# A change to a kernel

A Trainium2 kernel in raw Bass. Each change is traced through the code before it is run; then its result is given, and at the end why.

## The inputs

From the reference program:

~~~python
kernel_name = 'mk_recurrent_d1_jaxref_r8_3ca12a'
~~~

The reference program's inputs, by name, type and shape:

~~~text
L0_attn_x: float32 [8, 512, 128]
L0_attn_ln1_w: float32 [128]
L0_attn_ln1_b: float32 [128]
L0_attn_in_proj_w: float32 [644, 128]
L0_attn_conv_w: float32 [384, 4]
L0_attn_conv_b: float32 [384]
L0_attn_dt_bias: float32 [4]
L0_attn_A_log: float32 [4]
L0_attn_D: float32 [4]
L0_attn_norm_w: float32 [256]
L0_attn_out_proj_w: float32 [128, 256]
L0_attn_ln2_w: float32 [128]
L0_attn_ln2_b: float32 [128]
L0_attn_mlp_w1: float32 [512, 128]
L0_attn_mlp_b1: float32 [512]
L0_attn_mlp_w2: float32 [128, 512]
L0_attn_mlp_b2: float32 [128]
L0_ffn_n1_w: float32 [128]
L0_ffn_n2_w: float32 [128]
L0_ffn_wq: float32 [128, 128]
L0_ffn_wk: float32 [128, 128]
L0_ffn_wv: float32 [128, 128]
L0_ffn_wo: float32 [128, 128]
L0_ffn_qn_w: float32 [8]
L0_ffn_kn_w: float32 [8]
L0_ffn_gate_w: float32 [4, 128]
L0_ffn_e0_up: float32 [256, 128]
L0_ffn_e0_down: float32 [128, 256]
L0_ffn_e1_w1: float32 [256, 128]
L0_ffn_e1_w2: float32 [256, 128]
L0_ffn_e1_down: float32 [128, 256]
L0_ffn_e2_l1: float32 [256, 128]
L0_ffn_e2_l2: float32 [256, 256]
L0_ffn_e2_l3: float32 [256, 256]
L0_ffn_e2_l4: float32 [128, 256]
L0_ffn_e3_down: float32 [128, 128]
L0_ffn_e3_up: float32 [256, 128]
L0_ffn_e3_out: float32 [128, 256]
~~~

## The kernel

This version passes the check below. Parts that the changes do not touch are left out, as marked.

~~~python
from contextlib import ExitStack
import concourse.bass as bass
from concourse import mybir
F32 = mybir.dt.float32
F32R = mybir.dt.float32r
BF16 = mybir.dt.bfloat16
ALU = mybir.AluOpType
ACT = mybir.ActivationFunctionType
AX = mybir.AxisListType
P = 128
B, L, D = 8, 512, 128
T = L // P
NH, HP, NS = 4, 64, 64
DI = NH * HP
CONV = DI + 2 * NS
TAPS = 4
AH, HD = 16, 8
G = 4
E = 4
MASKED = 32
OC = D - MASKED
EPS = 1e-5
EPS_RMS = 1.1920929e-07
FMAX = 3.4028234663852886e38
NEG = -1e30
EXP_LN = "natural_log_exp_and_others"
UNIT = ((0, 512),), ((0, 512),), ((0, 384),), ((0, 384),), ((0, 256), (256, 128)), ((0, 256), (256, 128))
UNITS = len(UNIT)
MAX_AT = {e: 3 * UNITS + e for e in range(UNITS)}
LAST_MAX = max(MAX_AT)
TAP_AT = {0: (0, 2), 2: (0, 1), 4: (0, 0), 6: (1, 2), 8: (1, 1), 10: (1, 0)}
WEIGHTS_FROM = 5
SIGMOID_AT = {5: (0, 1, 2), 9: (3, 4)}
JOIN_AT = {11: (0, 1), 15: (2,)}
XN_AT = {3: (0, 1), 4: (2, 3)}
STATS_AT = 11
NORM_AT = (12, 13, 16)
W_COLS = {}
# ... lines 39 to 45 left out
W_TOTAL = _at
W_HEAD = W_COLS["zdt"][1]
V_LN1W, V_LN1B, V_N1W, V_LN2W, V_LN2B, V_N2W = range(6)
V_B1, V_NORM, V_CONVB, V_CONVW, V_DCH = 6, 10, 12, 15, 27
V_TOTAL = 29
R_DTB, R_ALOG, R_QN, R_KN, R_B2 = 0, 4, 8, 16, 24
R_TOTAL = 24 + D
def build(nc, x, weights, vectors, rows, consts, out):
    with ExitStack() as ctx:
        def sb(name, shape, dt=F32):
            return ctx.enter_context(nc.sbuf_tensor("sb_" + name, shape, dt))
        def ps(name, shape, dt=F32):
            return ctx.enter_context(nc.psum_tensor(name, shape, dt))
        per, lead, made = {}, {}, []
        def signal(name, per_round, ahead=0):
            sem = ctx.enter_context(nc.semaphore(name))
            per[sem.name], lead[sem.name] = per_round, ahead
            made.append(sem)
            return sem
        def at(sem, r, k):
            return (r + 2 + lead[sem.name]) * per[sem.name] + k
        W = sb("W", [P, W_TOTAL])
# ... lines 68 to 72 left out
        after = cst[:, 2 * P:3 * P]
        ones = cst[:, 3 * P:4 * P]
        future = cst[:, 4 * P:5 * P]
        before = cst[:, 5 * P:5 * P + 16].rearrange("p (e f) -> p e f", e=E)
# ... lines 77 to 83 left out
        def w(name):
            a, b = W_COLS[name]
            return W[:, a:b]
        def w2(name, n):
            return w(name).rearrange("p (h n) -> p h n", n=n)
# ... lines 89 to 102 left out
        qT = sb("qT", [P, G, L], F32R)
        kT = sb("kT", [P, G, L], F32R)
        va = sb("va", [P, T, AH, 32])
        mx = sb("mx", [P, T, G, 4])
        mhl = sb("mhl", [P, T, G, 4, 2])
        mT = sb("mT", [16, 2, L], F32R)
        pr = sb("pr", [P, 4, 2, L])
        oT = sb("oT", [P, 2, L])
        rden = sb("rden", [P, T, 4])
        ao = sb("ao", [P, T, D])
        aoT = sb("aoT", [P, L])
        xc = sb("xc", [P, 3, L + 3])
        cv = sb("cv", [P, 3, L])
        cm = sb("cm", [P, L])
        xact = sb("xact", [P, 3, L])
        cT = sb("cT", [NS, L])
        zraw = sb("zraw", [P, T, DI + NH])
        zs = zraw[:, :, 0:DI]
        sp = sb("sp", [P, 10, T, NH])
        dt = sb("dt", [P, T, NH])
        dta = sb("dta", [P, T, NH])
        dec = sb("dec", [P, 3, T, NH])
        rs = sb("rs", [P, 2, NH, P])
        es = sb("es", [P, 2, NH, P])
        gm = sb("gm", [P, 2, P])
        wm = sb("wm", [P, 2, NH, P])
        xdt = sb("xdt", [P, 2, DI])
        xw = sb("xw", [P, 2, DI])
        btok = sb("btok", [P, 2, NS])
        hst = sb("hst", [NS, DI])
        hdec = sb("hdec", [NS, DI])
        yc = sb("yc", [P, 2, DI])
        yz = sb("yz", [P, 2, DI])
        junk = sb("junk", [P, 2, DI])
        yss = sb("yss", [P, T])
        ry = sb("ry", [P, 3, T])
        yT = sb("yT", [P, 2, L])
        x1 = sb("x1", [P, T, D])
        x1n = sb("x1n", [P, T, D])
        x1T = sb("x1T", [P, L])
        st2 = sb("st2", [P, T, 6])
        mv2 = sb("mv2", [P, T, 2])
        r2 = sb("r2", [P, 2, T])
        x2 = sb("x2", [P, T, D])
        x2ss = sb("x2ss", [P, T])
# ... lines 148 to 163 left out
        S_all = ps("S", [P, 4, L])
        S = [S_all[:, 2 * i:2 * i + 2, :] for i in range(2)]
        R = [ps(f"R{i}", [P, L]) for i in range(4)]
        def bank(i):
            return S_all[:, i, :]
# ... lines 169 to 172 left out
        xres_loaded = signal("xres_loaded", 16)
        c_moved = signal("c_moved", 16)
        m_moved = [signal(f"m_moved{g}", 4 * 16) for g in range(G)]
        out_stored = signal("out_stored", 16)
# ... lines 177 to 179 left out
        pool_set = signal("pool_set", 0)
# ... lines 181 to 205 left out
        xt_ps = signal("xt_ps", T)
        y_ps = signal("y_ps", T)
        hn_ps = signal("hn_ps", T - 1)
# ... lines 209 to 274 left out
        h_sb = signal("h_sb", 1 + 2 * (T - 2))
# ... lines 276 to 287 left out
        def pair_of_exp(e):
            return e % 2 if e > LAST_MAX else 1
        def cols_of(u):
            return UNIT[u][-1][0] + UNIT[u][-1][1]
        def heads_of(u):
            return (0, 1) if u % 2 == 0 else (2, 3)
        @block.sync
        def _(sp_e):
            for sem in (x_loaded, xres_loaded, c_moved, *m_moved, out_stored):
                sp_e.sem_inc(sem, per[sem.name])
            sp_e.dma_start(xin[:], x[0].rearrange("(t p) c -> p t c", p=P)).then_inc(x_loaded, 16)
            sp_e.dma_start(cst[:], consts).then_inc(c_loaded, 16)
            sp_e.dma_start(vec[:], vectors).then_inc(c_loaded, 16)
            sp_e.dma_start(row[:], rows).then_inc(c_loaded, 16)
            sp_e.dma_start(W[:, 0:W_HEAD], weights[:, 0:W_HEAD]).then_inc(wh_loaded, 16)
            sp_e.dma_start(W[:, W_HEAD:W_TOTAL], weights[:, W_HEAD:W_TOTAL]).then_inc(wt_loaded, 16)
            sp_e.sem_inc(xres_loaded, 16)
            sp_e.sem_inc(out_stored, 16)
            def move_maxima(g):
                for j in range(4):
                    sp_e.dma_start(qT[32 * j + 24:32 * j + 26, g, :].bitcast(F32),
                                   mT[8 * (g % 2) + 2 * j:8 * (g % 2) + 2 * j + 2, g // 2, :].bitcast(F32))\
                        .then_inc(m_moved[g], 16)
            def rnd(r, tail, head, nxt):
                if tail:
                    sp_e.wait_ge(out_stored, at(out_stored, r, 0))
                    sp_e.dma_start(xres[:], x[r].rearrange("(t p) c -> p t c", p=P))\
                        .then_inc(xres_loaded, 16)
                if head:
                    sp_e.wait_ge(mT_sb, at(mT_sb, r, 1))
                    move_maxima(0)
                    move_maxima(1)
                    sp_e.wait_ge(y_ps, at(y_ps, r, 0))
                    sp_e.sem_inc(sp_passed, 1)
                    sp_e.wait_ge(conv_sb, at(conv_sb, r, 1))
                    sp_e.dma_start(cT[:], xact[NS:2 * NS, 2, :]).then_inc(c_moved, 16)
                    sp_e.wait_ge(xn_sb, at(xn_sb, r, 1))
                    sp_e.sem_inc(sp_passed, 1)
                    sp_e.wait_ge(xab_sb, at(xab_sb, r, 0))
                    sp_e.dma_start(xin[:], x[nxt].rearrange("(t p) c -> p t c", p=P))\
                        .then_inc(x_loaded, 16)
                    sp_e.wait_ge(mT_sb, at(mT_sb, r, 2))
                    move_maxima(2)
                    move_maxima(3)
                if tail and head:
                    sp_e.wait_ge(og_sb, at(og_sb, r, 3))
                    sp_e.dma_start(out[r].rearrange("(t p) c -> p t c", p=P), xres[:])\
                        .then_inc(out_stored, 16)
            rnd(-1, False, True, 1)
            with sp_e.Fori(0, B - 2) as r:
                rnd(r, True, True, r + 2)
            rnd(B - 2, True, True, B - 1)
            rnd(B - 1, True, False, None)
            for t in range(T):
                sp_e.wait_ge(last_join, 2 * t + 2)
                sp_e.dma_start(out[B - 1, t * P:(t + 1) * P, :], xres[:, t, :]).then_inc(last_stored, 16)
            sp_e.wait_ge(out_stored, at(out_stored, B - 1, 0))
            sp_e.wait_ge(last_stored, 16 * T)
        @block.tensor
        def _(pe):
            def mm(o, lhsT, rhs, start=True, stop=True):
                return pe.matmul(o, lhsT, rhs, start=start, stop=stop, skip_group_check=True)
            def transposes(o, src):
                for t in range(T):
                    i = pe.transpose(o[:, t * P:(t + 1) * P], src(t), ident)
                return i
            def prep_a(r):
                pe.wait_ge(xab_sb, at(xab_sb, r, 1))
                pe.wait_ge(seg_sb, at(seg_sb, r, T))
                transposes(R[1], lambda t: xa[:, t, :]).then_inc(xaT_ps, 1)
            def max_scores_of_four(r, g, part):
# ... lines 359 to 365 left out
                for j in range(4):
                    mm(bank(j)[:, first:ends].rearrange("p (i n) -> p i n", n=P), identb[:],
                       maskb[:].unsqueeze(1).broadcast_to([P, (ends - first) // P, P]), True, False)
                for at_col, n in blocks:
# ... lines 370 to 375 left out
            def mask_scores(r, m):
                u = m % UNITS
                first, ends = UNIT[u][0][1] - P, cols_of(u)
                if m == 3 * UNITS:
                    pe.wait_ge(dec_sb, at(dec_sb, r, 1))
                else:
                    pe.wait_ge(mx_sb, at(mx_sb, r, m))
                for b in range(2):
                    mm(S[0][:, b, first:ends].rearrange("p (i n) -> p i n", n=P), identb[:],
                       maskb[:].unsqueeze(1).broadcast_to([P, (ends - first) // P, P]), True, False)
            def max_scores(r, m):
                g, u = m // UNITS, m % UNITS
                for at_col, n in UNIT[u]:
                    i = n // P - 1
                    for b in range(2):
                        j = 32 * heads_of(u + 1)[b]
                        o = mm(S[0][:, b, at_col:at_col + n], qT[j:j + 32, g, i * P:(i + 1) * P],
                               kT[j:j + 32, g, 0:n], False, True)
                o.then_inc(s_ps, 1)
            def turn_maxima(r, pair, o):
                pe.wait_ge(mhl_sb, at(mhl_sb, r, 4 * pair + 4))
                if pair:
                    pe.wait_ge(seg_sb, at(seg_sb, r, 2))
                for t in range(T):
                    i = pe.transpose(o[0:16, t * P:(t + 1) * P],
                                     mhl[:, t, 2 * pair:2 * pair + 2].rearrange("p g j x -> p (g j x)"), ident)
                i.then_inc(mT_ps, 1)
# ... lines 403 to 420 left out
            def weigh_values(r, e):
# ... lines 422 to 429 left out
                for at_col, n in UNIT[u]:
                    i = T - n // P
                    for j in range(4):
                        o = mm(R[0][32 * j:32 * j + 32, i * P:L], va[:, i, 4 * g + j, :],
                               pr[:, (e + j // 2) % 4, j % 2, at_col:at_col + n], i == 0, i == T - 1)
                o.then_inc(pv_ps, 2)
            def turn_values(r, g):
                pe.wait_ge(oT_sb, at(oT_sb, r, g + 1))
                pe.wait_ge(yz_sb, at(yz_sb, r, g + 1))
                for t in range(T):
                    i = pe.transpose(R[3][:, t * P:(t + 1) * P], oT[:, g % 2, t * P:(t + 1) * P], ident)
                i.then_inc(ot_ps, 1)
            def cumulate(r):
                pe.wait_ge(dt_sb, at(dt_sb, r, 15))
                pe.wait_ge(mx_sb, at(mx_sb, r, 3 * UNITS))
                flat = dta[:].rearrange("p c h -> p (c h)")
                for n, lhs in enumerate((upto, after, ones)):
                    i = mm(S[0][:, 0, 16 * n:16 * n + 16], lhs, flat)
                i.then_inc(cum_ps, 1)
            def segments(r, c):
                pe.wait_ge(rs_sb, at(rs_sb, r, c + 1))
                if c == 0:
                    pe.wait_ge(moe_sb, at(moe_sb, r, 4 * E))
                elif c == 1:
                    pe.wait_ge(h_sb, at(h_sb, r, 1))
                else:
                    pe.wait_ge(h_sb, at(h_sb, r, 2 * c - 1))
                mm(R[1][:, :], after, rs[:, c % 2].rearrange("p h t -> p (h t)")).then_inc(seg_ps, 1)
            def scan_inputs(r, c):
                s = slice(c * P, (c + 1) * P)
                pe.wait_ge(conv_sb, at(conv_sb, r, 1))
                pe.wait_ge(c_moved, at(c_moved, r, 16))
                if c == 0:
                    pe.wait_ge(moe_sb, at(moe_sb, r, E))
                else:
                    pe.wait_ge(yT_sb, at(yT_sb, r, c))
                for n in range(3):
                    pe.transpose(R[2][:, n * P:(n + 1) * P], xact[:, n, s], ident)
                mm(R[2][:, 3 * P:4 * P], xact[0:NS, 2, s], cT[:, s]).then_inc(xt_ps, 1)
            def scan_outputs(r, c):
                s = slice(c * P, (c + 1) * P)
                pe.wait_ge(wm_sb, at(wm_sb, r, c + 1))
                pe.wait_ge(xdt_sb, at(xdt_sb, r, c + 1))
                if c == 0:
                    pe.wait_ge(moe_sb, at(moe_sb, r, 2 * E))
                else:
                    pe.wait_ge(h_sb, at(h_sb, r, 2 * c - 1))
                    pe.wait_ge(ao_sb, at(ao_sb, r, 2 * c))
                    mm(R[3][:, DI:2 * DI], cT[:, s], hst[:], True, False)
                for n in range(2):
                    mm(R[3][:, n * P:(n + 1) * P], xact[:, n, s], diag_d[:, n, :], c == 0 and n == 0, False)
                for h in range(NH):
                    i = mm(R[3][:, h * HP:(h + 1) * HP], wm[:, c % 2, h, :],
                           xdt[:, c % 2, h * HP:(h + 1) * HP], False, True)
                i.then_inc(y_ps, 1)
            def new_state(r, c):
                pe.wait_ge(xw_sb, at(xw_sb, r, c + 1))
                pe.wait_ge(gm_sb, at(gm_sb, r, c + 1))
                pe.wait_ge(seg_sb, at(seg_sb, r, c + 1))
                if c == 1:
                    pe.wait_ge(mT_sb, at(mT_sb, r, 2))
                mm(R[1][0:NS, 0:DI], btok[:, c % 2, :], xw[:, c % 2, :]).then_inc(hn_ps, 1)
            def turn_y(r, c):
                pe.wait_ge(yz_sb, at(yz_sb, r, c + 1))
                pe.wait_ge(gm_sb, at(gm_sb, r, c + 1))
                for n in range(2):
                    i = pe.transpose(R[2][:, n * P:(n + 1) * P], yz[:, c % 2, n * P:(n + 1) * P], ident)
                i.then_inc(yT_ps, 1)
            def ring_free(r, k):
                if k == 0:
                    pe.wait_ge(xfT_sb, at(xfT_sb, r, 1))
                elif k == 1:
                    pe.wait_ge(x1T_sb, at(x1T_sb, r, 1))
                elif k == 2:
                    pe.wait_ge(gate_sb, at(gate_sb, r, 1))
                elif k == 3:
                    pe.wait_ge(x2_sb, at(x2_sb, r, 2))
# ... lines 507 to 518 left out
            def up(r, k, name, n, src, ins=None):
                ring_free(r, k)
                if ins is not None:
                    pe.wait_ge(act_up, at(act_up, r, ins))
                if len(src) == 1:
                    lhs = [w(name)[:, n * P:(n + 1) * P]]
                else:
                    lhs = [w2(name, 256)[:, kk, n * P:(n + 1) * P] for kk in range(2)]
                for kk, (a, b) in enumerate(zip(lhs, src)):
                    i = mm(R[k % 4][:, :], a, b, kk == 0, kk == len(src) - 1)
                i.then_inc(up_ps, 1)
            def experts_down(r, t, head):
                ring_free(r, 22 + t)
                if t == 0:
                    pe.wait_ge(act_up, at(act_up, r, 17))
                    pe.wait_ge(h1_sb, at(h1_sb, r, 2))
                for e, (h, name) in enumerate(((h0, "e0d"), (h1, "e1d"), (h2c, "e2d"), (h3b, "e3d"))):
                    for n in range(2):
                        i = mm(R[(22 + t) % 4][:, e * OC:(e + 1) * OC], h[:, n, t * P:(t + 1) * P],
                               w2(name, OC)[:, n, :], n == 0, n == 1)
                i.then_inc(moe_ps, 1)
            def project_x(r, n):
                pe.wait_ge(qkv_sb, at(qkv_sb, r, n + 1))
                mm(bank(n), w("x")[:, n * P:(n + 1) * P], xaT[:]).then_inc(xbc_ps, 1)
            def project_z(r, n):
                t = (3, 0, 1, 2)[n]
                if n == 0:
                    pe.wait_ge(qkv_sb, at(qkv_sb, r, T))
                else:
                    pe.wait_ge(xc_sb, at(xc_sb, r, n))
                mm(bank(t)[:, 0:DI + NH], xaT[:, t * P:(t + 1) * P], w("zdt")).then_inc(z_ps, 1)
            def stage_b(r, tail, head):
                if tail:
# ... lines 552 to 562 left out
                if head:
                    pe.wait_ge(xbT_sb, at(xbT_sb, r, 0))
                    pe.wait_ge(p_sb, at(p_sb, r, 0))
                    for t in range(T):
                        mm(bank(t)[:, 0:3 * D], xbT[:, t * P:(t + 1) * P], w("qkv")).then_inc(qkv_ps, 1)
                if tail:
                    pe.wait_ge(ao3_sb, at(ao3_sb, r, 2))
# ... lines 570 to 613 left out
                def m_group(g, part):
                    if head:
                        max_scores_of_four(r, g, part)
# ... lines 617 to 652 left out
                if tail:
                    if head:
                        ring_free(r, 19)
                    else:
                        pe.wait_ge(act_up, at(act_up, r, 12))
                    mm(R[19 % 4][:, :], w("e1b")[:, P:2 * P], xfT[:]).then_inc(up_ps, 1)
                m_group(2, 2)
                if tail:
# ... lines 661 to 684 left out
            def stage_a(r):
                scan_inputs(r, 0)
                for e in range(G * UNITS):
                    g, u = e // UNITS, e % UNITS
                    if e > 1:
                        if e in MAX_AT:
                            mask_scores(r, MAX_AT[e])
                        exp_scores(r, e)
                        if e in MAX_AT:
                            max_scores(r, MAX_AT[e])
                    if u == 0 and g > 0:
                        turn_y(r, g - 1)
                    if u == 1 and g > 0:
                        weigh_values(r, e - 3)
                        segments(r, g)
                        scan_inputs(r, g)
                    if e == 2:
                        segments(r, 0)
                    if u == 3:
                        weigh_values(r, e - 3)
                        if g >= 1:
                            turn_values(r, g - 1)
                    if u == 4:
                        scan_outputs(r, g)
                    if u == 5:
                        if g < T - 1:
                            new_state(r, g)
                        weigh_values(r, e - 3)
                    if (g, u) == (1, 2):
                        turn_maxima(r, 1, R[1])
                    if (g, u) == (3, 3):
                        prep_a(r)
                turn_y(r, T - 1)
                weigh_values(r, G * UNITS - 2)
            for sem in pe_sems:
                pe.sem_inc(sem, per[sem.name])
            for sem in (op_ps, ot3_ps, aoT_ps, wo_ps, xfT_ps, x1T_ps, gate_ps, up_ps, mlp_ps, moe_ps):
                pe.sem_inc(sem, per[sem.name])
            pe.wait_ge(c_loaded, 48)
            pe.wait_ge(pool_set, 8)
            pe.wait_ge(dve_set, 7)
            pe.wait_ge(xab_sb, at(xab_sb, -2, 1))
            transposes(R[1], lambda t: xa[:, t, :]).then_inc(xaT_ps, 1)
            pe.wait_ge(wh_loaded, 16)
            stage_b(-1, False, True)
            stage_a(-1)
            pe.wait_ge(wt_loaded, 16)
            with pe.Fori(0, B - 1) as r:
                stage_b(r, True, True)
                stage_a(r)
            stage_b(B - 1, True, False)
        @block.scalar
        def _(act):
            def evac_qkv(r):
                act.wait_ge(rn_sb, at(rn_sb, r, 0))
                act.wait_ge(lo_sb, at(lo_sb, r, 0))
                act.wait_ge(pv_ps, at(pv_ps, r, 0))
                for t in range(T):
                    act.wait_ge(qkv_ps, at(qkv_ps, r, t + 1))
                    act.activation(qk[:, t].rearrange("p a h d -> p (a h d)"), bank(t)[:, 0:2 * D], ACT.Copy,
                                   scale=ratio[:, t:t + 1])
                    act.activation(va[:, t, :, 0:HD],
                                   bank(t)[:, 2 * D:3 * D].rearrange("p (h d) -> p h d", h=AH),
                                   ACT.Copy, scale=ratio[:, t:t + 1]).then_inc(qkv_sb, 1)
            def evac_maxima(r, pair, o):
                act.wait_ge(mT_ps, at(mT_ps, r, pair + 1))
                for g in (2 * pair, 2 * pair + 1):
                    act.wait_ge(m_moved[g], at(m_moved[g], r, 0))
                act.activation(mT[:, pair, :], o[0:16, :], ACT.Copy).then_inc(mT_sb, 1)
            def evac_values(r, g):
                act.wait_ge(pv_ps, at(pv_ps, r, UNITS * (g + 1)))
                if g == 1:
                    act.wait_ge(ot3_ps, at(ot3_ps, r, 1))
                else:
                    act.wait_ge(ot_ps, at(ot_ps, r, g - 1 if g else 0))
                act.activation(oT[:, g % 2, :], R[0][:, :], ACT.Copy).then_inc(oT_sb, 1)
            def evac_y(r, c):
                act.wait_ge(yT_ps, at(yT_ps, r, c + 1))
                act.wait_ge(op_ps, at(op_ps, r, 1))
                for n in range(2):
                    i = act.activation(yT[:, n, c * P:(c + 1) * P], R[2][:, n * P:(n + 1) * P], ACT.Copy,
                                       scale=vec[:, V_NORM + n:V_NORM + n + 1])
                i.then_inc(yT_sb, 1)
            def evac_a(r):
                act.wait_ge(xaT_ps, at(xaT_ps, r, 1))
                act.wait_ge(z_ps, at(z_ps, r, T))
                act.activation(xaT[:], R[1][:, :], ACT.Identity, bias=vec[:, V_LN1B:V_LN1B + 1],
                               scale=vec[:, V_LN1W:V_LN1W + 1]).then_inc(xaT_sb, 1)
            def evac_b(r):
                act.wait_ge(qkv_ps, at(qkv_ps, r, T))
                act.activation(xbT[:], R[1][:, :], ACT.Copy,
                               scale=vec[:, V_N1W:V_N1W + 1]).then_inc(xbT_sb, 1)
            def hidden(r, k, dst, func, bias=0.0):
                act.wait_ge(up_ps, at(up_ps, r, k + 1 if k < 15 else k))
                act.activation(dst, R[k % 4][:, :], func, bias=bias).then_inc(act_up, 1)
            def inverse_root(r, src, steps, sig, scale, which):
                act.activation(steps[:, 0, :], src, ACT.Ln, scale=scale,
                               bias=eps[:, which:which + 1]).then_inc(sig, 1)
                act.wait_ge(sig, at(sig, r, 1))
                act.activation(steps[:, 1, :], steps[:, 0, :], ACT.Exp, scale=-0.5).then_inc(sig, 1)
            def evac_xc(r, n):
                act.wait_ge(xbc_ps, at(xbc_ps, r, n + 1))
                act.activation(xc[:, n, 3:L + 3], bank(n), ACT.Copy).then_inc(xc_sb, 1)
            def evac_z(r, n):
                t = (3, 0, 1, 2)[n]
                act.wait_ge(z_ps, at(z_ps, r, n + 1))
                act.activation(zraw[:, t, :], bank(t)[:, 0:DI + NH], ACT.Copy).then_inc(z_sb, 1)
            def stage_b(r, tail, head):
                if tail:
# ... lines 794 to 880 left out
                if head:
# ... lines 882 to 884 left out
                    act.wait_ge(y_ps, at(y_ps, r, 0))
                    act.wait_ge(c_moved, at(c_moved, r, 0))
                    act.activation(xact[:], cv[:], ACT.Silu).then_inc(conv_sb, 1)
                if tail:
                    act.wait_ge(h1_sb, at(h1_sb, r, 0))
# ... lines 890 to 896 left out
            def exponentiate(r, e):
                act.wait_ge(e_ps, at(e_ps, r, e + 1))
                act.wait_ge(pv_ps, at(pv_ps, r, e - 3))
                n = cols_of(e % UNITS)
                act.activation(pr[:, e % 4, :, 0:n], S[pair_of_exp(e)][:, :, 0:n], ACT.Exp).then_inc(p_sb, 1)
            def negative_exp(r):
                act.wait_ge(moe_sb, at(moe_sb, r, T * E))
                act.wait_ge(og_sb, at(og_sb, r, 0))
                act.activation(gs[:], x2[:], ACT.Exp, scale=-1.0).then_inc(gs_sb, 1)
            def square_y(r, c):
                act.wait_ge(yz_sb, at(yz_sb, r, c + 1))
                act.wait_ge(ry_sb, at(ry_sb, r, 1))
                act.wait_ge(yss_sb, at(yss_sb, r, c - 1))
                act.wait_ge(x2ss_sb, at(x2ss_sb, r, 1))
                act.activation(junk[:, c % 2, :], yz[:, c % 2, :], ACT.Square,
                               accum_out=yss[:, c:c + 1]).then_inc(yss_sb, 1)
            def stage_a(r, tail):
                act.preload_act_table_set(EXP_LN)
                act.wait_ge(cum_ps, at(cum_ps, r, 1))
                act.wait_ge(h_sb, at(h_sb, r, 0))
                act.wait_ge(yc_sb, at(yc_sb, r, 0))
                act.wait_ge(xw_sb, at(xw_sb, r, 0))
                act.activation(dec[:].rearrange("p a c h -> p (a c h)"), S[0][:, 0, 0:48],
                               ACT.Exp).then_inc(dec_sb, 1)
                for e in range(G * UNITS):
                    g, u = e // UNITS, e % UNITS
                    exponentiate(r, e)
                    if u == 0 and g > 0:
                        evac_y(r, g - 1)
                    if u == 1 and g > 0:
                        evac_values(r, g - 1)
                    if u == (2 if g == 0 else 1):
                        act.wait_ge(seg_ps, at(seg_ps, r, g + 1))
                        act.wait_ge(wm_sb, at(wm_sb, r, g - 1))
                        act.activation(es[:, g % 2].rearrange("p h t -> p (h t)"), R[1][:, :],
                                       ACT.Exp).then_inc(seg_sb, 1)
                    if u == 1 and g > 0:
                        square_y(r, g - 1)
                    if (g, u) == (1, 2):
                        evac_maxima(r, 1, R[1])
                    if e == 3 and tail:
                        negative_exp(r)
                    if (g, u) == (3, 3):
                        evac_a(r)
                        evac_b(r)
                evac_y(r, T - 1)
                square_y(r, T - 1)
                evac_values(r, G - 1)
# ... lines 945 to 948 left out
            act.wait_ge(c_loaded, 48)
            act.wait_ge(pool_set, 3)
            act.preload_act_table_set(EXP_LN)
            act.activation(neg_a[:], row[:, R_ALOG:R_ALOG + NH], ACT.Exp).then_inc(act_set, 1)
# ... lines 953 to 965 left out
        def _(dve):
            tt, ts, stt = dve.tensor_tensor, dve.tensor_scalar, dve.scalar_tensor_tensor
            def vcol(n):
                return vec[:, n:n + 1]
            def values(r, g, turned, done):
                view = R[3][:, :].rearrange("p (t j x) -> p t j x", t=T, j=4)
                dve.wait_ge(turned, at(turned, r, g + 1 if g < 3 else 1))
                dve.wait_ge(aoT_ps, at(aoT_ps, r, 1 if g < 3 else 0))
                dve.reciprocal(rden[:], view[:, :, :, HD]).then_inc(done, 1)
                dve.wait_ge(done, at(done, r, 2 * g + 1 if g < 3 else 1))
                tt(ao[:, :, 32 * g:32 * g + 32].rearrange("p t (j d) -> p t j d", j=4),
                   view[:, :, :, 0:HD], rden[:].unsqueeze(3).broadcast_to([P, T, 4, HD]),
                   ALU.mult).then_inc(done, 1)
            def maxima(r, m):
                g, u = m // UNITS, m % UNITS
                heads = heads_of(u) if g < 3 else heads_of(u + 1)
                found = S[u % 2 if g < 3 else 0]
                dve.wait_ge(s_ps, at(s_ps, r, m + 1))
                for at_col, n in UNIT[u]:
                    o = dve.tensor_reduce(mx[:, n // P - 1, g, heads[0]:heads[1] + 1],
                                          found[:, :, at_col:at_col + n], AX.X, ALU.max, negate=True)
                o.then_inc(mx_sb, 1)
            def split_maxima(r, g):
                dve.wait_ge(mx_sb, at(mx_sb, r, UNITS * (g + 1)))
                dve.wait_ge(mT_ps, at(mT_ps, r, g // 2 - 1))
                dve.tensor_copy(mhl[:, :, g, :, 0].bitcast(F32R), mx[:, :, g, :]).then_inc(mhl_sb, 1)
                dve.wait_ge(mhl_sb, at(mhl_sb, r, 2 * g + 1))
                tt(mhl[:, :, g, :, 1], mx[:, :, g, :], mhl[:, :, g, :, 0],
                   ALU.subtract).then_inc(mhl_sb, 1)
            def conv_tap(r, n, k):
                if k == TAPS - 2:
                    dve.wait_ge(conv_act, at(conv_act, r, n + 1))
                else:
                    dve.wait_ge(conv_dve, at(conv_dve, r, (TAPS - 1) * n + 2 - k))
                stt(out=cv[:, n], in0=xc[:, n, k:k + L], scalar=vcol(V_CONVW + TAPS * n + k), in1=cv[:, n],
                    op0=ALU.mult, op1=ALU.add).then_inc(conv_dve, 1)
            def stats(r):
                dve.wait_ge(x_loaded, at(x_loaded, r, 16))
                for t in range(T):
                    i = dve.bn_stats(st6[:, t, :], xin[:, t, :])
                i.then_inc(stat_sb, 1)
                dve.wait_ge(stat_sb, at(stat_sb, r, 1))
                dve.sem_inc(dve_passed, 1)
                for t in range(T):
                    i = dve.bn_aggr(mv[:, t, :], st6[:, t, :])
                i.then_inc(stat_sb, 1)
            def norms(r):
                dve.wait_ge(rn_sb, at(rn_sb, r, 8))
                dve.wait_ge(xaT_ps, at(xaT_ps, r, 0))
                for t in range(T):
                    i = ts(xa[:, t, :], xin[:, t, :], mv[:, t, 0:1], lnv[:, 5, t:t + 1],
                           ALU.subtract, ALU.mult)
                i.then_inc(xab_sb, 1)
# ... lines 1019 to 1038 left out
            def gate_weights(r):
                prob = gt[:, 6]
                dve.wait_ge(gexp_sb, at(gexp_sb, r, 1))
                dve.tensor_reduce(g1[:, 1, :], gt[:, 5], AX.X, ALU.add).then_inc(wts_sb, 1)
                yield
                dve.wait_ge(wts_sb, at(wts_sb, r, 1))
# ... lines 1045 to 1061 left out
                dve.wait_ge(wts_sb, at(wts_sb, r, 6))
                tt(gq[:, 0], gq[:, 0], gq[:, 1], ALU.add).then_inc(wts_sb, 1)
                yield
                dve.wait_ge(wts_sb, at(wts_sb, r, 7))
                dve.tensor_reduce(gt[:, 7], gq[:, 0], AX.X, ALU.add).then_inc(wts_sb, 1)
                yield
                dve.wait_ge(wts_sb, at(wts_sb, r, 8))
# ... lines 1069 to 1071 left out
                dve.wait_ge(wts_sb, at(wts_sb, r, 9))
                dve.tensor_reduce(g1[:, 3, :], gt[:, 8], AX.X, ALU.add).then_inc(wts_sb, 1)
                yield
                dve.wait_ge(wts_sb, at(wts_sb, r, 10))
                ts(g1[:, 1, :], g1[:, 3, :], 1e-8, None, ALU.add).then_inc(wts_sb, 1)
                yield
                dve.wait_ge(wts_sb, at(wts_sb, r, 11))
# ... lines 1079 to 1084 left out
            def time_steps(r):
                dve.wait_ge(spe_sb, at(spe_sb, r, 1))
                ts(sp[:, 3], sp[:, 2], 2.0, None, ALU.add).then_inc(dt_sb, 1)
                yield
                dve.wait_ge(dt_sb, at(dt_sb, r, 1))
# ... lines 1090 to 1112 left out
                stt(out=dt[:], in0=sp[:, 8], scalar=2.0, in1=sp[:, 9], op0=ALU.mult,
                    op1=ALU.add).then_inc(dt_sb, 1)
                yield
                dve.wait_ge(dt_sb, at(dt_sb, r, 14))
# ... lines 1117 to 1121 left out
            def stage_b(r, tail, head):
                if tail:
# ... lines 1124 to 1128 left out
                    for t in range(T):
                        stt(out=x1[:, t, :], in0=R[2][:, t * P:(t + 1) * P], scalar=ry[:, 1, t:t + 1],
                            in1=xn[:, t, :], op0=ALU.mult, op1=ALU.add).then_inc(x1_sb, 1)
                if tail:
                    dve.wait_ge(x1_sb, at(x1_sb, r, T))
# ... lines 1134 to 1142 left out
                    tt(x2[:, :, MASKED:D], R[3][:, 0:T * OC].rearrange("p (t c) -> p t c", t=T),
                       xn[:, :, MASKED:D], ALU.add).then_inc(x2_sb, 1)
                    dve.tensor_copy(x2[:, :, 0:MASKED], xn[:, :, 0:MASKED]).then_inc(x2_sb, 1)
                if tail:
# ... lines 1147 to 1152 left out
                if head:
                    dve.wait_ge(sq_sb, at(sq_sb, r, 1))
                    dve.tensor_reduce(rqk[:, 0], sq[:].rearrange("p t a h d -> p (t a h) d"), AX.X,
                                      ALU.add).then_inc(ssqk_sb, 1)
                if tail:
                    dve.wait_ge(r3_sb, at(r3_sb, r, 2))
# ... lines 1159 to 1193 left out
                if head:
                    dve.wait_ge(z_sb, at(z_sb, r, T))
                    tt(sp[:, 0], zraw[:, :, DI:DI + NH],
                       row[:, R_DTB:R_DTB + NH].unsqueeze(1).broadcast_to([P, T, NH]),
                       ALU.add).then_inc(spa_sb, 1)
                    dve.wait_ge(spa_sb, at(spa_sb, r, 1))
                    stt(out=sp[:, 1], in0=sp[:, 0], scalar=-1.0, in1=sp[:, 0], op0=ALU.mult,
# ... lines 1201 to 1227 left out
                if tail:
# ... lines 1229 to 1235 left out
                    tt(x1[:], R[0][:, :].rearrange("p (t c) -> p t c", t=T), x1[:],
                       ALU.add).then_inc(sv_sb, 1)
                for t in range(T):
                    if tail:
                        dve.wait_ge(moe_ps, at(moe_ps, r, t + 1))
                        for e in range(E):
# ... lines 1242 to 1245 left out
                            stt(out=x2[:, t, MASKED:D], in0=R[(22 + t) % 4][:, e * OC:(e + 1) * OC],
                                scalar=wts[:, t, e:e + 1], in1=x2[:, t, MASKED:D],
                                op0=ALU.mult, op1=ALU.add).then_inc(moe_sb, 1)
                    if head and t < 2:
                        maxima(r, MAX_AT[t])
            def sigmoid(r, step):
                if step == 0:
                    dve.wait_ge(gs_sb, at(gs_sb, r, 1))
                    ts(gs[:], gs[:], 1.0, None, ALU.add).then_inc(gr_sb, 1)
                else:
                    dve.wait_ge(gr_sb, at(gr_sb, r, 1))
                    dve.reciprocal(gs[:, step - 1, :], gs[:, step - 1, :]).then_inc(gr_sb, 1)
            def join(r, step):
                if step == 0:
                    dve.wait_ge(gr_sb, at(gr_sb, r, 1 + T))
                    tt(gs[:], x2[:], gs[:], ALU.mult).then_inc(og_sb, 1)
                elif step == 1:
                    dve.wait_ge(sv_sb, at(sv_sb, r, 1))
                    dve.wait_ge(og_sb, at(og_sb, r, 1))
                    tt(gs[:], x1[:], gs[:], ALU.mult).then_inc(og_sb, 1)
                else:
                    dve.wait_ge(og_sb, at(og_sb, r, 2))
                    dve.wait_ge(xres_loaded, at(xres_loaded, r, 16))
                    tt(xres[:], gs[:], xres[:], ALU.add).then_inc(og_sb, 1)
            def scan_products(r, c):
                dve.wait_ge(xt_ps, at(xt_ps, r, c + 1))
                dve.wait_ge(y_ps, at(y_ps, r, c - 1))
                dve.wait_ge(xw_sb, at(xw_sb, r, c - 1 if c >= 2 else 0))
                dve.wait_ge(hn_ps, at(hn_ps, r, c - 1 if c >= 2 else 0))
                tt(xdt[:, c % 2, :].rearrange("p (h d) -> p h d", h=NH),
                   R[2][:, 0:DI].rearrange("p (h d) -> p h d", h=NH),
                   dt[:, c, :].unsqueeze(2).broadcast_to([P, NH, HP]), ALU.mult).then_inc(xdt_sb, 1)
                dve.tensor_copy(btok[:, c % 2, :], R[2][:, DI:DI + NS])
                tt(gm[:, c % 2, :], R[2][:, 3 * P:4 * P], upto, ALU.mult).then_inc(gm_sb, 1)
            def scan_weights(r, c):
                dve.wait_ge(seg_sb, at(seg_sb, r, c + 1))
                dve.wait_ge(gm_sb, at(gm_sb, r, c + 1))
                dve.wait_ge(y_ps, at(y_ps, r, c - 1))
                tt(wm[:, c % 2], es[:, c % 2], gm[:, c % 2, :].unsqueeze(1).broadcast_to([P, NH, P]),
                   ALU.mult).then_inc(wm_sb, 1)
            def scan_combine(r, c):
                dve.wait_ge(y_ps, at(y_ps, r, c + 1))
                dve.wait_ge(zs_sb, at(zs_sb, r, 1))
                dve.wait_ge(yT_ps, at(yT_ps, r, c - 1))
                dve.wait_ge(yss_sb, at(yss_sb, r, c - 1))
                if c == 0:
                    y = R[3][:, 0:DI]
                else:
                    tt(yc[:, 0, :].rearrange("p (h d) -> p h d", h=NH),
                       R[3][:, DI:2 * DI].rearrange("p (h d) -> p h d", h=NH),
                       dec[:, 0, c, :].unsqueeze(2).broadcast_to([P, NH, HP]), ALU.mult)\
                        .then_inc(yc_sb, 1)
                    dve.wait_ge(yc_sb, at(yc_sb, r, 2 * c - 1))
                    tt(yc[:, 1, :], R[3][:, 0:DI], yc[:, 0, :], ALU.add).then_inc(yc_sb, 1)
                    dve.wait_ge(yc_sb, at(yc_sb, r, 2 * c))
                    y = yc[:, 1, :]
                tt(yz[:, c % 2, :], y, zraw[:, c, 0:DI], ALU.mult).then_inc(yz_sb, 1)
            def scan_state(r, c):
                dve.wait_ge(hn_ps, at(hn_ps, r, c + 1))
                if c == 0:
                    dve.tensor_copy(hst[:], R[1][0:NS, 0:DI]).then_inc(h_sb, 1)
                else:
                    tt(hdec[:].rearrange("p (h d) -> p h d", h=NH),
                       hst[:].rearrange("p (h d) -> p h d", h=NH),
                       dec[0:NS, 2, c, :].unsqueeze(2).broadcast_to([NS, NH, HP]),
                       ALU.mult).then_inc(h_sb, 1)
                    dve.wait_ge(h_sb, at(h_sb, r, 2 * c))
                    tt(hst[:], R[1][0:NS, 0:DI], hdec[:], ALU.add).then_inc(h_sb, 1)
            def stage_a(r, tail):
                dve.wait_ge(rn_sb, at(rn_sb, r, 0))
                for e in range(G * UNITS):
                    g, u = e // UNITS, e % UNITS
                    if u == 5:
                        scan_combine(r, g)
                    if e in MAX_AT and e > 1:
                        maxima(r, MAX_AT[e])
                        if MAX_AT[e] % UNITS == UNITS - 1:
                            split_maxima(r, MAX_AT[e] // UNITS)
                    if u == 1:
                        scan_products(r, g)
                    if u == 2:
                        scan_weights(r, g)
                    if u == 3 and g >= 1:
                        values(r, g - 1, ot_ps, ao_sb)
                    if u == 5 and g < T - 1:
                        scan_state(r, g)
                    for t in XN_AT.get(e, ()):
                        i = ts(xn[:, t, :], xin[:, t, :], mv[:, t, 0:1], lnv[:, 1, t:t + 1],
                               ALU.subtract, ALU.mult)
                        if t == T - 1:
                            i.then_inc(xn_sb, 1)
                    if e == STATS_AT:
                        stats(r)
                    if tail:
                        for step in SIGMOID_AT.get(e, ()):
                            sigmoid(r, step)
                        for step in JOIN_AT.get(e, ()):
                            join(r, step)
                    if e == NORM_AT[-1] + 1:
                        norms(r)
# ... lines 1346 to 1370 left out
            for t in range(T):
                dve.wait_ge(last_silu, t + 1)
                tt(gs[:, t, :], x1[:, t, :], gs[:, t, :], ALU.mult).then_inc(last_join, 1)
                dve.wait_ge(last_join, 2 * t + 1)
                tt(xres[:, t, :], gs[:, t, :], xres[:, t, :], ALU.add).then_inc(last_join, 1)
        @block.gpsimd
        def _(pool):
            tt, ts = pool.tensor_tensor, pool.tensor_scalar
            def first_norms(r, step):
                var = mv[:, :, 1]
                if step == 0:
                    pool.wait_ge(stat_sb, at(stat_sb, r, 2))
                    pool.wait_ge(xn_sb, at(xn_sb, r, 1))
                    pool.wait_ge(xab_sb, at(xab_sb, r, 0))
                    pool.sem_inc(pool_passed, 1)
                    ts(lnv[:, 0, :], var, 1.0, EPS, ALU.mult, ALU.add).then_inc(rn_sb, 1)
                    pool.wait_ge(rn_sb, at(rn_sb, r, 1))
                    tt(lnv[:, 1, :], lnv[:, 0, :], minus_half[:, 0:T], ALU.pow).then_inc(rn_sb, 1)
                elif step == 1:
                    pool.wait_ge(rn_sb, at(rn_sb, r, 2))
                    tt(lnv[:, 2, :], lnv[:, 1, :], lnv[:, 1, :], ALU.mult).then_inc(rn_sb, 1)
                    pool.wait_ge(rn_sb, at(rn_sb, r, 3))
                    tt(lnv[:, 3, :], lnv[:, 2, :], var, ALU.mult).then_inc(rn_sb, 1)
                    pool.wait_ge(rn_sb, at(rn_sb, r, 4))
                    pool.sem_inc(pool_passed, 1)
                    ts(lnv[:, 4, :], lnv[:, 3, :], 1.0, EPS, ALU.mult, ALU.add).then_inc(rn_sb, 1)
                    ts(lnv[:, 5, :], lnv[:, 3, :], 1.0, EPS_RMS, ALU.mult, ALU.add).then_inc(rn_sb, 1)
                else:
                    pool.wait_ge(rn_sb, at(rn_sb, r, 6))
                    tt(lnv[:, 6:8, :].rearrange("p a t -> p (a t)"),
                       lnv[:, 4:6, :].rearrange("p a t -> p (a t)"), minus_half[:],
                       ALU.pow).then_inc(rn_sb, 1)
                    pool.wait_ge(rn_sb, at(rn_sb, r, 7))
                    pool.sem_inc(pool_passed, 1)
                    pool.wait_ge(qkv_sb, at(qkv_sb, r, T))
                    tt(lnv[:, 5, :], lnv[:, 6, :], lnv[:, 1, :], ALU.mult).then_inc(rn_sb, 1)
                    tt(lnv[:, 0, :], lnv[:, 7, :], lnv[:, 6, :], ALU.mult).then_inc(rn_sb, 1)
                    pool.wait_ge(rn_sb, at(rn_sb, r, 9))
                    tt(ratio[:], lnv[:, 0, :], lnv[:, 4, :], ALU.mult).then_inc(rn_sb, 1)
            def stage_b(r, tail, head):
                if head:
# ... lines 1412 to 1418 left out
                    ts(cv[:, n], xc[:, n, 3:3 + L], vec[:, V_CONVW + 4 * n + 3:V_CONVW + 4 * n + 4],
                       vec[:, V_CONVB + n:V_CONVB + n + 1], ALU.mult, ALU.add).then_inc(conv_pool, 1)
                    for i, k in enumerate((2, 1, 0)):
                        tap = V_CONVW + 4 * n + k
# ... lines 1423 to 1425 left out
                        ts(cm[:], xc[:, n, k:k + L], vec[:, tap:tap + 1], 0.0, ALU.mult,
                           ALU.add).then_inc(conv_pool, 1)
                        pool.wait_ge(conv_pool, at(conv_pool, r, 2 * i + 2))
                        tt(cv[:, n], cv[:, n], cm[:], ALU.add).then_inc(conv_pool, 1)
                if tail:
                    pool.wait_ge(x1n_sb, at(x1n_sb, r, 1))
                    tt(x1[:], x1[:], row[:, R_B2:R_B2 + D].unsqueeze(1).broadcast_to([P, T, D]),
                       ALU.add).then_inc(x1b_sb, 1)
            def decays(r, c, tail):
                pool.wait_ge(dt_sb, at(dt_sb, r, 15))
                if c == 0 and tail:
                    pool.wait_ge(up_ps, at(up_ps, r, 11))
                pool.wait_ge(seg_ps, at(seg_ps, r, c - 1))
                tt(rs[:, c % 2], upto.unsqueeze(1).broadcast_to([P, NH, P]),
                   dta[:, c, :].unsqueeze(2).broadcast_to([P, NH, P]), ALU.mult).then_inc(rs_sb, 1)
            def stage_a(r, tail):
                decays(r, 0, tail)
                for e in range(G * UNITS):
                    g, u = e // UNITS, e % UNITS
                    pool.wait_ge(p_sb, at(p_sb, r, e + 1))
                    pool.sem_inc(pool_passed, 1)
                    keep = pr[:, e % 4, :, 0:cols_of(u)]
                    pattern = [[0, 2], [1, P]]
                    if len(UNIT[u]) == 2:
                        keep = pr[:, e % 4].rearrange("p b (i n) -> p b i n", n=2 * P)[:, :, :, 0:P]
                        pattern = [[0, 2], [0, 2], [1, P]]
                    else:
                        keep = keep[:, :, 0:P]
                    pool.affine_select(out=keep, in_=keep, compare_op=ALU.is_ge, fill=0.0, base=0,
                                       pattern=pattern, channel_multiplier=-1)\
                        .then_inc(pm_sb, 1)
                    if u == 2 and g < T - 1:
                        pool.wait_ge(xdt_sb, at(xdt_sb, r, g + 1))
                        pool.wait_ge(dec_sb, at(dec_sb, r, 1))
                        pool.wait_ge(hn_ps, at(hn_ps, r, g - 1 if g >= 2 else 0))
                        tt(xw[:, g % 2, :].rearrange("p (h d) -> p h d", h=NH),
                           xdt[:, g % 2, :].rearrange("p (h d) -> p h d", h=NH),
                           dec[:, 1, g, :].unsqueeze(2).broadcast_to([P, NH, HP]),
                           ALU.mult).then_inc(xw_sb, 1)
                    if u == 3 and g < T - 1:
                        decays(r, g + 1, tail)
                    if e in NORM_AT:
                        first_norms(r, NORM_AT.index(e))
            for sem in pool_sems:
                pool.sem_inc(sem, per[sem.name])
            for sem in (x1b_sb,):
                pool.sem_inc(sem, per[sem.name])
            pool.memset(minus_half[:], -0.5).then_inc(pool_set, 1)
            pool.memset(eps[:, 0:1], EPS).then_inc(pool_set, 1)
            pool.memset(eps[:, 1:2], EPS_RMS).then_inc(pool_set, 1)
            pool.memset(va[:], 0.0).then_inc(pool_set, 1)
            pool.memset(tokqk[:], 0.0).then_inc(pool_set, 1)
            pool.memset(xc[:, :, 0:3], 0.0).then_inc(pool_set, 1)
            for step in range(3):
                first_norms(-2, step)
            pool.wait_ge(pool_set, 5)
            pool.memset(va[:, :, :, HD:HD + 1], 1.0).then_inc(pool_set, 1)
            pool.memset(tokqk[:, :, 1, :, 3 * HD:3 * HD + 2], 1.0).then_inc(pool_set, 1)
            pool.wait_ge(c_loaded, 48)
            stage_b(-1, False, True)
            stage_a(-1, False)
            with pool.Fori(0, B - 1) as r:
                stage_b(r, True, True)
                stage_a(r, True)
            stage_b(B - 1, True, False)
def kernel(**inputs):
    import numpy as np
    import concourse.bacc as bacc
    from concourse.bass_utils import run_bass_kernel_spmd
    a = {k.removeprefix("L0_"): np.asarray(v) for k, v in inputs.items()}
    f32 = np.float32
    def halves(m, n):
        return np.concatenate([m[i * P:(i + 1) * P] for i in range(n)], axis=1)
    proj = a["attn_in_proj_w"].T
    blocks = {
        "qkv": np.concatenate([a["ffn_wq"].T, a["ffn_wk"].T, a["ffn_wv"].T], axis=1),
        "x": proj[:, DI:DI + CONV],
        "zdt": np.concatenate([proj[:, 0:DI], proj[:, DI + CONV:]], axis=1),
        "wo": a["ffn_wo"].T[:, MASKED:],
        "op": halves(a["attn_out_proj_w"].T, 2),
# ... lines 1506 to 1522 left out
    def cols(v, n=1):
        return v.reshape(n, P).T
# ... lines 1525 to 1530 left out
    at = np.arange(P)
# ... lines 1532 to 1538 left out
    aps = [nc.dram_tensor(n, v.shape, mybir.dt.from_np(v.dtype), kind="ExternalInput").ap()
           for n, v in arrays.items()]
    out = nc.dram_tensor("out", (B, L, D), F32, kind="ExternalOutput").ap()
# ... lines 1542 to 1545 left out
~~~

## The check

Each version is built for the chip and then run in the instruction-level simulator with its race detector on. The run must end, and the outputs must be finite and agree with the reference within bounds. A version can fail by a data race, a semaphore race, a deadlock, NaN or inf, wrong values, a read of memory that it has not written, or a refusal by the build. The simulator fills memory that was never written with NaN and refuses most reads of bytes that still belong to an earlier tile.

## Change 1, to the kernel above

~~~diff
--- before.py
+++ after.py
@@ -115,7 +115,7 @@
         cv = sb("cv", [P, 3, L])
         cm = sb("cm", [P, L])
         xact = sb("xact", [P, 3, L])
-        cT = sb("cT", [NS, L])
+        cT = sb("cT", [P, L])
         zraw = sb("zraw", [P, T, DI + NH])
         zs = zraw[:, :, 0:DI]
         sp = sb("sp", [P, 10, T, NH])
@@ -128,8 +128,8 @@
         wm = sb("wm", [P, 2, NH, P])
         xdt = sb("xdt", [P, 2, DI])
         xw = sb("xw", [P, 2, DI])
-        btok = sb("btok", [P, 2, NS])
-        hst = sb("hst", [NS, DI])
+        btok = sb("btok", [P, 2, P])
+        hst = sb("hst", [P, DI])
         hdec = sb("hdec", [NS, DI])
         yc = sb("yc", [P, 2, DI])
         yz = sb("yz", [P, 2, DI])
@@ -320,7 +320,7 @@
                     sp_e.wait_ge(y_ps, at(y_ps, r, 0))
                     sp_e.sem_inc(sp_passed, 1)
                     sp_e.wait_ge(conv_sb, at(conv_sb, r, 1))
-                    sp_e.dma_start(cT[:], xact[NS:2 * NS, 2, :]).then_inc(c_moved, 16)
+                    sp_e.dma_start(cT[0:NS, :], xact[NS:2 * NS, 2, :]).then_inc(c_moved, 16)
                     sp_e.wait_ge(xn_sb, at(xn_sb, r, 1))
                     sp_e.sem_inc(sp_passed, 1)
                     sp_e.wait_ge(xab_sb, at(xab_sb, r, 0))
@@ -465,7 +465,7 @@
                     pe.wait_ge(yT_sb, at(yT_sb, r, c))
                 for n in range(3):
                     pe.transpose(R[2][:, n * P:(n + 1) * P], xact[:, n, s], ident)
-                mm(R[2][:, 3 * P:4 * P], xact[0:NS, 2, s], cT[:, s]).then_inc(xt_ps, 1)
+                mm(R[2][:, 3 * P:4 * P], xact[:, 2, s], cT[:, s]).then_inc(xt_ps, 1)
             def scan_outputs(r, c):
                 s = slice(c * P, (c + 1) * P)
                 pe.wait_ge(wm_sb, at(wm_sb, r, c + 1))
@@ -488,7 +488,7 @@
                 pe.wait_ge(seg_sb, at(seg_sb, r, c + 1))
                 if c == 1:
                     pe.wait_ge(mT_sb, at(mT_sb, r, 2))
-                mm(R[1][0:NS, 0:DI], btok[:, c % 2, :], xw[:, c % 2, :]).then_inc(hn_ps, 1)
+                mm(R[1][:, 0:DI], btok[:, c % 2, :], xw[:, c % 2, :]).then_inc(hn_ps, 1)
             def turn_y(r, c):
                 pe.wait_ge(yz_sb, at(yz_sb, r, c + 1))
                 pe.wait_ge(gm_sb, at(gm_sb, r, c + 1))
@@ -721,7 +721,7 @@
             for sem in (op_ps, ot3_ps, aoT_ps, wo_ps, xfT_ps, x1T_ps, gate_ps, up_ps, mlp_ps, moe_ps):
                 pe.sem_inc(sem, per[sem.name])
             pe.wait_ge(c_loaded, 48)
-            pe.wait_ge(pool_set, 8)
+            pe.wait_ge(pool_set, 11)
             pe.wait_ge(dve_set, 7)
             pe.wait_ge(xab_sb, at(xab_sb, -2, 1))
             transposes(R[1], lambda t: xa[:, t, :]).then_inc(xaT_ps, 1)
@@ -1275,7 +1275,7 @@
                 tt(xdt[:, c % 2, :].rearrange("p (h d) -> p h d", h=NH),
                    R[2][:, 0:DI].rearrange("p (h d) -> p h d", h=NH),
                    dt[:, c, :].unsqueeze(2).broadcast_to([P, NH, HP]), ALU.mult).then_inc(xdt_sb, 1)
-                dve.tensor_copy(btok[:, c % 2, :], R[2][:, DI:DI + NS])
+                dve.tensor_copy(btok[:, c % 2, 0:NS], R[2][:, DI:DI + NS])
                 tt(gm[:, c % 2, :], R[2][:, 3 * P:4 * P], upto, ALU.mult).then_inc(gm_sb, 1)
             def scan_weights(r, c):
                 dve.wait_ge(seg_sb, at(seg_sb, r, c + 1))
@@ -1303,14 +1303,14 @@
             def scan_state(r, c):
                 dve.wait_ge(hn_ps, at(hn_ps, r, c + 1))
                 if c == 0:
-                    dve.tensor_copy(hst[:], R[1][0:NS, 0:DI]).then_inc(h_sb, 1)
+                    dve.tensor_copy(hst[0:NS, :], R[1][0:NS, 0:DI]).then_inc(h_sb, 1)
                 else:
                     tt(hdec[:].rearrange("p (h d) -> p h d", h=NH),
-                       hst[:].rearrange("p (h d) -> p h d", h=NH),
+                       hst[0:NS, :].rearrange("p (h d) -> p h d", h=NH),
                        dec[0:NS, 2, c, :].unsqueeze(2).broadcast_to([NS, NH, HP]),
                        ALU.mult).then_inc(h_sb, 1)
                     dve.wait_ge(h_sb, at(h_sb, r, 2 * c))
-                    tt(hst[:], R[1][0:NS, 0:DI], hdec[:], ALU.add).then_inc(h_sb, 1)
+                    tt(hst[0:NS, :], R[1][0:NS, 0:DI], hdec[:], ALU.add).then_inc(h_sb, 1)
             def stage_a(r, tail):
                 dve.wait_ge(rn_sb, at(rn_sb, r, 0))
                 for e in range(G * UNITS):
@@ -1476,6 +1476,9 @@
             pool.memset(va[:], 0.0).then_inc(pool_set, 1)
             pool.memset(tokqk[:], 0.0).then_inc(pool_set, 1)
             pool.memset(xc[:, :, 0:3], 0.0).then_inc(pool_set, 1)
+            pool.memset(cT[:], 0.0).then_inc(pool_set, 1)
+            pool.memset(hst[:], 0.0).then_inc(pool_set, 1)
+            pool.memset(btok[:], 0.0).then_inc(pool_set, 1)
             for step in range(3):
                 first_norms(-2, step)
             pool.wait_ge(pool_set, 5)
~~~

### Trace

1. The hunks, in order.
- `cT` grows from [64, 512] to [128, 512].
- `btok` grows to [128, 2, 128], `hst` to [128, 256].
- The SP DMA now writes `cT[0:NS, :]`, semaphore `c_moved` unchanged.
- The `scan_inputs` matmul contracts over 128 partitions: `xact[:, 2, s]` with `cT[:, s]`, into `R[2][:, 384:512]`.
- The `new_state` matmul writes `R[1][:, 0:DI]` on 128 partitions.
- The PE prologue wait on `pool_set` goes from 8 to 11.
- VectorE writes `btok[:, c % 2, 0:NS]` and reads and writes `hst[0:NS, :]`.
- Three Pool memsets zero `cT`, `hst`, `btok`, each incrementing `pool_set`, placed before `first_norms(-2, step)` and `pool.wait_ge(pool_set, 5)`.
- Unchanged but affected: `mm(R[3][:, DI:2 * DI], cT[:, s], hst[:], True, False)` now has K = 128.

2. Space. Partition counts do not alter bytes per partition for `cT` (2048) or `hst` (1024). `btok` goes from 2·64·4 = 512 to 1024 bytes, 512 more. `W_TOTAL` and several tensors are left out, so the total cannot be formed.

3. Shapes and legality. `scan_inputs`: lhsT [128, 128], rhs [128, 128], output [128, 128]. `scan_outputs`: lhsT [128, 128], rhs [128, 256], output [128, 256]. `new_state`: lhsT `btok[:, c % 2, :]` [128, 128], rhs [128, 256], output 128 partitions × 256 fp32, inside one bank, starting at partition 0. The memsets target SBUF, which GpSimd can write. All legal.

4. Values. `scan_inputs` sums over partitions 0–63 as before, plus partitions 64–127 of `xact[:, 2, s]` times `cT[64:128]`, which is zero. `xact[:]` is written whole by the Silu, so those factors are finite and the added terms are 0. `scan_outputs` for c = 1, 2, 3 adds 0·0 terms. `new_state` for c = 0, 1, 2 yields rows 0–63 as before and rows 64–127 zero, since `btok` columns 64–127 are zero. No later instruction writes the padded parts: the DMA, the `btok` copy and `scan_state` all stop at `NS`. The zeros last for every round.

5. `pool_set` count. Pool increments in issue order: `minus_half` 1, `eps` 2 and 3, `va` 4, `tokqk` 5, `xc` 6, `cT` 7, `hst` 8, `btok` 9, `va` ones 10, `tokqk` ones 11. The old total was 6 + 2 = 8, matching the old PE wait. The new total is 11, matching the new wait, so PE waits for every memset. No deadlock arises there.

6. The smaller waits: `act.wait_ge(pool_set, 3)` and `pool.wait_ge(pool_set, 5)`. Can different increments meet them now? The Trainium skill, GPSIMD Engine Reference, states that every core receives each instruction and that an instruction completes only when all eight cores are done; core k runs its share of N before N+1. Each core issues its shares in order, and memsets 7–9 come after 6 on every core. Only Pool increments `pool_set`, and the added increments sit after positions 3 and 5, so the third and fifth increments remain the second `eps` memset and the `tokqk` memset. Any VectorE wait on `pool_set` would lie in lines 953–965 or 1346–1370, which are left out. A wait for 7 or 8 there would now be met earlier; the printed lines show none.

7. Neighbours on Pool. The memsets touch only `cT`, `hst`, `btok`. The next instructions, in `first_norms`, touch `lnv`, `mv`, `minus_half`, `ratio`. There is no overlap with the new three.

8. Is the `cT` memset ordered before the first DMA into `cT[0:NS, :]`? SP never waits on `pool_set`. In `rnd(-1, False, True, 1)` it waits `mT_sb` at `at(mT_sb, -1, 1)` before `move_maxima(0)`, and the `cT` DMA is issued later on the same queue. `mT_sb` is incremented by `evac_maxima`, which waits `mT_ps`; `mT_ps` is incremented by the PE transposes in `turn_maxima`. Every PE compute instruction follows `pe.wait_ge(pool_set, 11)`. The wait asks for one increment beyond the preload of round −1, so a real `turn_maxima(-1, 0, ...)` must have completed. The chain is memset → `pool_set` 11 → PE → `mT_ps` → ACT → `mT_sb` → SP → DMA. The pair-0 call sites lie in the omitted parts of `stage_b`, but the printed functions are the producers of those semaphores. The write-after-write is ordered.

9. First VectorE write of `btok`. `scan_products(-1, 0)` waits `xt_ps` at `at(xt_ps, -1, 1)` = 1·4 + 1 = 5; the preload of one round is 4, so it needs the `scan_inputs` matmul, which is after the wait for 11. Ordered. PE reads `btok` in `new_state` after `gm_sb`, whose increment follows the copy on VectorE, as before the change.

10. First VectorE write of `hst`. `scan_state(-1, 0)` waits `hn_ps` at 1·3 + 1 = 4, one beyond the preload of 3, met by `new_state(-1, 0)` on PE. The memset is again behind `pool_set` 11. PE reads of the padded rows follow the same wait directly.

11. The wider write into bank `R[1]`, partitions 64–127, columns 0–255. Who else touches those quadrants?
- `segments(r, c)` writes all of `R[1]`; ACT reads it into `es` and increments `seg_sb`. `new_state` waits `seg_sb` at c + 1: 1 for c = 0, 2 for c = 1, 3 for c = 2. That ACT read covers all 128 partitions, so it is complete.
- `turn_maxima(r, 1, R[1])` at (1, 2) writes partitions 0–15; `evac_maxima` reads them; `new_state` for c = 1 waits `mT_sb` at 2. Covered.
- `prep_a` at (3, 3), `evac_a`, `evac_b` come after the last `new_state` at (2, 5). In the next round, `new_state(r, 0)` waits `seg_sb` at 1, from an ACT instruction queued after those evacuations, and `segments(r, 0)` has already overwritten the whole bank.
- After `new_state(r, c)`, the next writer is `segments(r, c + 1)`, which waits `h_sb` at 1, 3, 5 for c + 1 = 1, 2, 3. `scan_state` increments give 1 after c = 0, 3 after c = 1, 5 after c = 2, total 5 = 1 + 2·(T − 2). Each follows `hn_ps`, so the wide matmul has completed.
Nobody reads the new zero rows.

12. Written-bits. `new_state` uses `start=True` by default. The Trainium skill, PSUM — Partial Sum Buffer, states that such a matmul clears the bits over the bank on the quadrants it writes, now all four. No printed accumulation group is open in `R[1]` during `stage_a`: `segments` is a single matmul with `start=True`, and the transposes precede or follow under the waits of step 11. The output extents in `R[2]` and `R[3]` are unchanged.

13. New read extent `xact[64:128, 2, s]` on PE. It follows `conv_sb` at 1. The next round's Silu overwrites `xact` after `act.wait_ge(y_ps, at(y_ps, r, 0))`, met by the last `scan_outputs` matmul, which is issued after the last `scan_inputs`; matmuls complete in program order. The concurrent DMA only reads those partitions.

14. Weighing. No printed line produces a race, an unwritten read or a changed value. The riskiest new access is the first SP DMA into `cT[0:NS, :]` against the Pool memset of `cT`; it is closed by `pe.wait_ge(pool_set, 11)` together with `sp_e.wait_ge(mT_sb, at(mT_sb, r, 1))`. Residual risks are an unseen wait on `pool_set` and 512 more bytes of SBUF. The forecast is a pass.

Verdict before the run: it passes the check (chance of passing: 88 in 100).

### Result

The version passed the check. It also gave the right result on a Trainium2 chip.

## Why change 1 passed

A near version failed with a data race:

~~~text
RaceCondition: Serialization hazard (Pool instruction with Q7 core 4 writing SBUF partitions 64-79 then Pool instruction with Q7 core 0 writing SBUF partitions 64-79): the earlier instruction is Pool instruction #10 and engine Pool is only synchronized with Pool instructions through #4 when the current instruction issues; two Q7 cores both reading, or both writing, the same 16 SBUF partitions at the same time can corrupt data and hang the Pool engine (seen on trn2 hardware). Make the Pool engine wait for the earlier instruction's completion before it issues the current one.
Earlier instruction:
[cut]
~~~

From that version to this one:

~~~diff
--- before.py
+++ after.py
@@ -1477,7 +1477,7 @@
             pool.memset(tokqk[:], 0.0).then_inc(pool_set, 1)
             pool.memset(xc[:, :, 0:3], 0.0).then_inc(pool_set, 1)
-            pool.memset(cT[NS:P, :], 0.0).then_inc(pool_set, 1)
-            pool.memset(hst[NS:P, :], 0.0).then_inc(pool_set, 1)
-            pool.memset(btok[:, :, NS:P], 0.0).then_inc(pool_set, 1)
+            pool.memset(cT[:], 0.0).then_inc(pool_set, 1)
+            pool.memset(hst[:], 0.0).then_inc(pool_set, 1)
+            pool.memset(btok[:], 0.0).then_inc(pool_set, 1)
             for step in range(3):
                 first_norms(-2, step)
~~~

The three new Pool memsets were the easiest place to break. The rule comes from the message: two Q7 cores writing the same 16 SBUF partitions at once can corrupt data and hang Pool. Cores are counted from the operand's start partition. The Trainium skill, GPSIMD Engine Reference, adds that consecutive Pool instructions are no barrier between cores.

In the near version `pool.memset(cT[NS:P, :], 0.0)` starts at partition 64, so core 0 writes partitions 64-79. The memset before it, `pool.memset(xc[:, :, 0:3], 0.0)`, starts at partition 0, so core 4 writes 64-79. No Pool wait stands between them. This fits the message's core 4 then core 0, and is likely the pair, since the instructions are cut. The tensors differ; the shared partitions suffice. `btok[:, :, NS:P]` after `hst[NS:P, :]` would likely give the reverse pair; the message does not report it.

Here `cT[:]`, `hst[:]` and `btok[:]` start at partition 0 like their neighbours, so core 4 keeps 64-79 throughout.

These whole memsets also cover bytes that the DMA and VectorE write later. `pe.wait_ge(pool_set, 11)` counts all 9 + 2 memsets. The first writes wait on `mT_sb`, `xt_ps` and `hn_ps`, which follow PE work. The padding stays zero, so the wider matmuls add only zero terms.

The trace in hindsight. The trace missed the risk the near version exposed. Step 7 compared tensors only and never checked that the memsets start at partition 0.

Steps 5 and 8 to 11 carried the verdict; their counts (11; 5; 4; 1, 3, 5) recount correctly.

Step 13 is false in "New read extent `xact[64:128, 2, s]` on PE": the transpose of `xact[:, n, s]` at n = 2 already read all 128 partitions.

Step 6 is false in placing a possible VectorE wait on `pool_set` in lines 953–965: those lines come before `def _(dve):`, and other left-out VectorE lines could hold such a wait as well as 1346–1370. Step 8 rested on left-out call sites; steps 8 to 10 on preloads whose semaphore lists are left out. The pass settles both doubts: the 512 extra bytes fit, and no unseen `pool_set` wait raced.

To carry over. When adding a Pool memset or compute instruction, compare its start partition with that of unsynchronised Pool neighbours, even on other tensors. Where both read, or both write, overlapping partitions, a different start can put another Q7 core on the same 16 partitions, and then a wait or an explicit drain is needed between them.
